# A change to a kernel

A Trainium2 kernel in raw Bass. Each change is traced through the code before it is run; then its result is given, and at the end why.

## The inputs

The reference program's inputs, by name, type and shape:

~~~text
x: float32 [6250, 128]
src: int32 [206250]
dst: int32 [206250]
L0_gnn_W1: float32 [128, 128]
L0_gnn_b1: float32 [128]
L0_gnn_W2: float32 [256, 128]
L0_gnn_b2: float32 [128]
L0_gnn_W3: float32 [128, 128]
L0_gnn_b3: float32 [128]
L1_gnn_we_dst: float32 [128]
L1_gnn_we_src: float32 [128]
L1_gnn_be: float32 []
L1_gnn_w_proj: float32 [128, 128]
L1_gnn_b_proj: float32 [128]
L1_gnn_w1: float32 [256, 128]
L1_gnn_b1: float32 [128]
L1_gnn_w2: float32 [128, 128]
L1_gnn_b2: float32 [128]
L1_gnn_gamma: float32 [128]
L1_gnn_beta: float32 [128]
~~~

## The kernel

This version passes the check below. Parts that the changes do not touch are left out, as marked.

~~~python
import concourse.bass as bass
from concourse import mybir
from contextlib import ExitStack
N = 6250
E = 206250
F = 128
T = 128
# ... lines 8 to 17 stand in the diff
BLOCKS = 2 * HALVES
NP = BLOCKS * 128
LAST = N - (BLOCKS - 2) * 128
TAB = 132
CH = 512
CHUNKS = N // CH
EPS = 1e-5
SLOPE = 0.01
NEG = -1.0e38
assert TILES == PASS * PASSES == ROWS * COLS and PASS == GT * GROUPS
def build(nc, x, src, dst, W1, b1, W2, b2, W3, b3, we_dst, we_src, be, w_proj, b_proj,
# ... lines 29 to 31 left out
    ds = bass.ds
    nc.disable_value_cache = True
    p_tab = nc.dram_tensor("p_tab", (NP, F), fp32, kind="Internal").ap()
# ... lines 35 to 40 stand in the diff
        def sb(name, shape, dt=fp32):
            return ctx.enter_context(nc.sbuf_tensor(name, shape, dt))
# ... lines 43 to 55 stand in the diff
        base = rows[64:65, :].bitcast(i32)
        idx = sb("idx", [128, PASS], i32)
# ... lines 58 to 64 stand in the diff
        bnst, bnmv = sb("bnst", [128, CHUNKS + 1, 6]), sb("bnmv", [128, 2])
        scl, shf, eps = sb("scl", [128, 1]), sb("shf", [128, 1]), sb("eps", [128, 1])
        top = [0]
        def z(shape, dt=fp32):
            n = 1
            for s in shape:
                n *= s
            words = n if dt != bf16 else n // 2
            assert top[0] + words <= ZW
            part = Z[:, top[0]:top[0] + words]
            top[0] += words
            assert top[0] <= ZW, top[0]
            if dt != fp32:
                part = part.bitcast(dt)
            if len(shape) == 2:
                part = part.rearrange("p (a b) -> p a b", a=shape[0])
            if len(shape) == 3:
                part = part.rearrange("p (a b c) -> p a b c", a=shape[0], b=shape[1])
            return part
# ... lines 84 to 88 left out
        xin = [z([2, 128]) for _ in range(2)]
        xTs = [z([256]) for _ in range(2)]
        hTs = [z([256]) for _ in range(2)]
        pqs = [z([2, 256]) for _ in range(2)]
# ... lines 93 to 122 stand in the diff
        xin_in = [sem(f"xin_in{i}") for i in range(2)]
        xt_tr, xt_cp, h_mm, h_ev, pq_mm, pq_ev = (sem(n) for n in ("xt_tr", "xt_cp", "h_mm", "h_ev", "pq_mm", "pq_ev"))
        pq_out = [sem(f"pq_out{i}") for i in range(2)]
        meta_out, cont_out, list_tr, list_ev = sem("meta_out"), sem("cont_out"), sem("list_tr"), sem("list_ev")
        idx_ok = sem("idx_ok")
# ... lines 128 to 144 stand in the diff
            "aff_ok", "n2_st", "n2_tr", "n2_add", "n2_bn", "stat2_ok", "sq2_ok", "nm2_ok"))
        out_done = [sem(f"out_done{i}") for i in range(2)]
        turns = {e: sem(f"turns_{e}") for e in ("pool", "act", "dve", "pe", "sp")}
        def after(eng, s, n):
            if not isinstance(n, int) or n > 0:
                eng.wait_ge(s, n)
        def settle(eng, name):
            eng.sem_inc(turns[name], 1)
        def over(eng, full, stages, width=None, tail=None):
            lag = max(k for k, _ in stages)
            first = 4
            def step(h, p, static):
                for k, f in stages:
                    if static and not 0 <= h - k <= full:
                        continue
                    f(h - k, (p - k) % 2, tail if static and h - k == full else width)
            for h in range(first):
                step(h, h % 2, True)
            assert lag <= first and full % 2 == 0
            with eng.Fori(first // 2, full // 2) as i:
                step(i * 2, 0, False)
                step(i * 2 + 1, 1, False)
            for h in range(full, full + 1 + lag):
                step(h, h % 2, True)
        def groups(eng, stages):
            def a_pass(i, upto=GROUPS):
                for g in range(upto):
                    for k, f in stages:
                        gg, ii = (g - k, i) if g >= k else (g - k + GROUPS, i - 1)
                        if isinstance(i, int) and (ii < 0 or ii >= PASSES):
                            continue
                        f(ii * GROUPS + gg, gg, ii)
            a_pass(0)
            with eng.Fori(1, PASSES) as i:
                a_pass(i)
            a_pass(PASSES, max(k for k, _ in stages))
        def bases(engine, t, n):
            _, got = nc.values_load_multi_w_load_instructions(base[0:1, ds(t, n)], engines=(engine,), min_val=0, max_val=NP - 128)
            return got
        def used2(k, g):
            return k if g == 0 else k - 1
        def ring(g):
            return 2 if g == GROUPS - 1 else g % 2
        block = ctx.enter_context(nc.Block())
# ... lines 189 to 207 stand in the diff
                after(sp, xt_tr, h - 1)
                settle(sp, "sp")
                if w:
                    sp.dma_start(xin[p][0:LAST, 0, :], x[(BLOCKS - 2) * 128:N, :]).then_inc(xin_in[p], 16)
# ... lines 212 to 233 left out
            def windows(i, g):
                at = bases(mybir.EngineType.SP, i * PASS + g * GT, GT)
                after(sp, x_mm, (i - 1) * GROUPS + g + 1)
                settle(sp, "sp")
                for j in range(GT):
                    sp.dma_start(Pwin[:, g * GT + j, :], p_tab[ds(at[j], 128), :]).then_inc(win_in[g], 16)
# ... lines 240 to 246 stand in the diff
                                 meta[k:k + 1, ds(i * (PASS * T) + a * CH, (b - a) * CH)].broadcast_to([128, (b - a) * CH])).then_inc(bc_in[half], 16)
            def first_layer(i):
# ... lines 249 to 255 left out
            with sp.Fori(1, PASSES) as i:
                first_layer(i)
            def store_tab(h, p, w):
                sp.wait_ge(cp_ok, h + 1)
# ... lines 260 to 276 stand in the diff
                if w:
                    sp.dma_start(out[(BLOCKS - 2) * 128:N, :], outs[p][0:LAST, 0, :]).then_inc(out_done[p], 16)
                else:
                    sp.dma_start(out[ds(h * 256, 256), :].rearrange("(b p) f -> p b f", p=128), outs[p]).then_inc(out_done[p], 16)
# ... lines 281 to 284 left out
        def _(pool):
            nc.gpsimd.memset(ident[:, :], 0.0).then_inc(turns["pool"], 1)
# ... lines 287 to 295 stand in the diff
            nc.gpsimd.memset(brow[:, 1, :], 0.0).then_inc(consts, 1)
            pool.wait_ge(turns["pool"], 1)
            nc.gpsimd.affine_select(out=ident[:, :], in_=ident[:, :], compare_op=ALU.not_equal, fill=1.0, base=0,
                                    pattern=[[-1, 128]], channel_multiplier=1).then_inc(consts, 1)
# ... lines 300 to 311 left out
            half = PASS // 2
# ... lines 313 to 320 left out
            def gather_q(i):
                indices(i, 0, [(landed[g], i * 64) for g in range(7)])
                pool.wait_ge(idx_ok, i * 2 + 1)
                for g in range(GROUPS):
# ... lines 325 to 329 left out
                    for j in range(g * GT, g * GT + GT):
                        pool.indirect_dma_start(G[:, j, 0:F], None, q_tab[:, :],
                                                bass.IndirectOffsetOnAxis(ap=idx[:, j:j + 1], axis=0)).then_inc(landed[g], 16)
            gather_q(0)
            with pool.Fori(1, PASSES) as i:
# ... lines 335 to 340 stand in the diff
            def gather_x1(i):
                for s in range(2):
# ... lines 343 to 351 stand in the diff
                                                bass.IndirectOffsetOnAxis(ap=idx[:, u:u + 1], axis=0)).then_inc(rows_landed[s], 16)
            gather_x1(0)
            with pool.Fori(1, PASSES) as i:
# ... lines 355 to 361 stand in the diff
                after(act, pq_mm, h - 1)
                nc.scalar.activation(hTs[p], bank[2 + p][:, 0:256], ACT.Identity, bias=B1).then_inc(h_ev, 1)
            over(act, HALVES - 1, [(0, h_evac)])
            for k, (to, n) in enumerate(((srcT, 0), (relT, 1), (endT, 2))):
                for c in range(0, COLS, 4):
# ... lines 367 to 372 stand in the diff
                nc.scalar.activation(M1[ring(g)], bank[g % 2][:, :], ACT.Relu).then_inc(relu_ok, 1)
            def evac(k, g, i):
# ... lines 375 to 381 stand in the diff
                settle(act, "act")
                nc.scalar.activation(stg[p][:, :], accT[:, ds(h * 256, 256)], ACT.Relu, bias=B3).then_inc(n1_st, 1)
            over(act, HALVES - 1, [(0, bias_relu)])
            act.wait_ge(stat_ok, 1)
            nc.scalar.activation(tmp[:, :], var[:, :], ACT.Sqrt, bias=eps[:, :]).then_inc(sq_ok, 1)
            def keep(h, p, w):
                act.wait_ge(nm_ok, 2 * h + 2)
                settle(act, "act")
                nc.scalar.copy(X[:, ds(h * 2, 2), 0:F], stg[p][:, :].rearrange("p (b f) -> p b f", b=2)).then_inc(cp_ok, 1)
            def keep_t(h, p, w):
                act.wait_ge(n1_t2, h + 1)
                settle(act, "act")
# ... lines 394 to 415 stand in the diff
                nc.scalar.activation(ex[p][:, 0:w], mn[p][:, 0:w], ACT.Exp).then_inc(ex_ok, 1)
            def relu1(c, p, w):
# ... lines 418 to 428 left out
            def affine(h, p, w):
                after(act, n2_tr, h - 1)
                settle(act, "act")
                nc.scalar.activation(stg[p][:, :], H[:, ds(h * 256, 256)], ACT.Identity, bias=shf[:, :], scale=scl[:, :]).then_inc(n2_st, 1)
            over(act, HALVES - 1, [(0, affine)])
            act.wait_ge(stat2_ok, 1)
# ... lines 435 to 441 stand in the diff
                after(pe, xt_cp, h - 1)
                for b in range(2):
                    last = nc.tensor.transpose(bank[p][:, b * 128:(b + 1) * 128], xin[p][:, b, :], ident[:, :])
                last.then_inc(xt_tr, 1)
# ... lines 446 to 449 left out
            def mm_pq(h, p, w):
                pe.wait_ge(h_ev, h + 1)
                after(pe, pq_ev, h - 1)
                for b in range(2):
                    last = nc.tensor.matmul(bank[4 + p][:, b * 256:(b + 1) * 256], hTs[p][:, b * 128:(b + 1) * 128],
# ... lines 455 to 466 left out
            def pre(k, g, i):
# ... lines 468 to 471 left out
                for j in range(GT):
                    o = bank[g % 2][:, j * 128:(j + 1) * 128]
                    nc.tensor.matmul(o, G[:, g * GT + j, 0:F], ident[:, :], start=True, stop=False)
                    last = nc.tensor.matmul(o, Pwin[:, g * GT + j, :], OH[ring(g)][:, j * 128:(j + 1) * 128], start=False, stop=True)
                last.then_inc(x_mm, 1)
            def mm3(k, g, i):
# ... lines 478 to 480 left out
            def tr_s(k, g, i):
                pe.wait_ge(scan_ok, k + 1)
                after(pe, st_ok, used2(k, g))
                for j in range(GT):
                    last = nc.tensor.transpose(bank[4 + g % 2][:, j * 128:(j + 1) * 128], S[ring(g)][:, j * 128:(j + 1) * 128], ident[:, :])
                last.then_inc(s_tr, 1)
            def pick(k, g, i):
                pe.wait_ge(st_ok, k + 1)
                pe.wait_ge(eoh_ok, k + 1)
                after(pe, acc_ok, used2(k, g) * GT)
                for j in range(GT):
# ... lines 492 to 498 stand in the diff
                for b in range(2):
                    last = nc.tensor.transpose(bank[p][:, b * 128:(b + 1) * 128], stg[p][:, b * 128:(b + 1) * 128], ident[:, :])
                last.then_inc(n1_tr, 1)
            over(pe, HALVES - 1, [(0, tr_1)])
            def tr_2(h, p, w):
                pe.wait_ge(nm_ok, 2 * h + 2)
                after(pe, x1t_ok, h - 1)
                for b in range(2):
                    last = nc.tensor.transpose(bank[2 + p][:, b * 128:(b + 1) * 128], stg[p][:, b * 128:(b + 1) * 128], ident[:, :])
                last.then_inc(n1_t2, 1)
# ... lines 509 to 552 stand in the diff
                nc.tensor.matmul(bank[2 + p][:, 0:w], w1s[:, 0, :], ctxb[p][:, 0:w], start=True, stop=False)
                nc.tensor.matmul(bank[2 + p][:, 0:w], w1s[:, 1, :], accT[:, ds(c * CH, w)], start=False, stop=True).then_inc(h1_mm, 1)
            def mm_h2(c, p, w):
                pe.wait_ge(h1_ok, c + 1)
                after(pe, h2_ok, c - 1)
                nc.tensor.matmul(bank[4 + p][:, 0:w], w2s[:, :], h1[p][:, 0:w], start=True, stop=True).then_inc(h2_mm, 1)
            over(pe, CHUNKS, [(0, mm_c), (1, mm_h1), (2, mm_h2)], width=CH, tail=N - CHUNKS * CH)
            def tr_3(h, p, w):
                pe.wait_ge(n2_st, h + 1)
                after(pe, n2_add, h - 1)
                for b in range(2):
                    last = nc.tensor.transpose(bank[p][:, b * 128:(b + 1) * 128], stg[p][:, b * 128:(b + 1) * 128], ident[:, :])
                last.then_inc(n2_tr, 1)
            over(pe, HALVES - 1, [(0, tr_3)])
        @block.vector
        def _(dve):
            v = nc.vector
            done = [0]
            def chain(ins):
# ... lines 572 to 580 stand in the diff
            dve.wait_ge(lists_in, 16 * 8)
            v.tensor_copy(srcF[R], S0[R]).then_inc(prep, 1)
            v.tensor_tensor(rel[R], here, D[R, :, 1:2].broadcast_to([ROWS, COLS, T]), ALU.subtract).then_inc(prep, 1)
            chain(v.tensor_tensor(flag[R], here, before, ALU.not_equal))
# ... lines 585 to 600 left out
            def ev_pq(h, p, w):
                dve.wait_ge(pq_mm, h + 1)
                after(dve, pq_out[p], (h - p) * 16)
                v.tensor_tensor(pqs[p], bank[4 + p][:, :].rearrange("p (b n) -> p b n", b=2),
                                brow[:, :, :].rearrange("p a n -> p (a n)").unsqueeze(1).broadcast_to([128, 2, 256]), ALU.add).then_inc(pq_ev, 1)
            over(dve, HALVES - 1, [(0, cp_x), (2, ev_pq)])
            dve.wait_ge(list_ev, 12)
            dve.wait_ge(rows_in, 16)
# ... lines 609 to 619 stand in the diff
                after(dve, scan_ok, k)
                first = isinstance(k, int) and k == 0
                v.tensor_tensor_scan(out=S[ring(g)], data0=bc[:, 1, g * CH:(g + 1) * CH], data1=bank[2 + g % 2][:, :],
                                     initial=NEG if first else S[ring((g - 1) % GROUPS)][:, CH - 1:CH], op0=ALU.add, op1=ALU.max).then_inc(scan_ok, 1)
            def ends(k, g, i):
# ... lines 625 to 627 left out
            def add_up(j):
                def f(k, g, i):
                    if j == 0:
                        at[0] = bases(mybir.EngineType.DVE, k * GT, GT)
                    win = accT[:, ds(at[0][j], 128)]
                    if j == 0:
                        dve.wait_ge(o_mm, k + 1)
# ... lines 635 to 641 stand in the diff
                    xs = X[:, ds(h * 2, 2), 0:F]
                    v.tensor_tensor(xs, xs, bank[p][:, 0:256].rearrange("p (b f) -> p b f", b=2), ALU.add).then_inc(sem_add, 1)
# ... lines 644 to 676 left out
            def src_logit(h, p, w):
                dve.wait_ge(nm_ok, 2 * h + 2)
                after(dve, ls_ok, 2 * h - 2)
# ... lines 680 to 718 stand in the diff
                dve.wait_ge(cr, 3 * q + 2)
# ... lines 720 to 779 stand in the diff
                after(dve, h1_mm, c - 1)
                v.scalar_tensor_tensor(out=ctxb[p][:, 0:w], in0=ex[p][:, 0:w], scalar=-1.0, in1=mx[p][:, 0:w], op0=ALU.add, op1=ALU.add).then_inc(ctx_ok, 1)
# ... lines 782 to 824 left out
~~~

## The check

Each version is built for the chip and then run in the instruction-level simulator with its race detector on. The run must end, and the outputs must be finite and agree with the reference within bounds. A version can fail by a data race, a semaphore race, a deadlock, NaN or inf, wrong values, a read of memory that it has not written, or a refusal by the build. The simulator fills memory that was never written with NaN and refuses most reads of bytes that still belong to an earlier tile.

## Change 1, to the kernel above

~~~diff
--- before.py
+++ after.py
@@ -8,10 +8,11 @@
 TILES = -(-E // T)
 PASS = 52
 PASSES = TILES // PASS
-LD = 13
 GT = 4
 GROUPS = PASS // GT
 SC = PASS // 2
+HC = SC // 2
+LD = HC
 ROWS = 124
 COLS = TILES // ROWS
 HALVES = 25
@@ -35,6 +36,7 @@
     q_tab = nc.dram_tensor("q_tab", (NP, F), fp32, kind="Internal").ap()
     x1_tab = nc.dram_tensor("x1_tab", (NP, TAB), fp32, kind="Internal").ap()
     meta = nc.dram_tensor("meta", (4, TILES * T), bf16, kind="Internal").ap()
+    ld_d = nc.dram_tensor("ld_d", (1, NP), fp32, kind="Internal").ap()
     cont_d = nc.dram_tensor("cont_d", (1, TILES), fp32, kind="Internal").ap()
     ctx = ExitStack()
     with ctx:
@@ -43,13 +45,14 @@
         def sem(name):
             return ctx.enter_context(nc.semaphore(name))
         ident, iota_n, ones = sb("ident", [128, 128]), sb("iota_n", [128, 128]), sb("ones", [128, 128])
-        iota_p = sb("iota_p", [128, 1])
+        den_row = sb("den_row", [128, 128])
         W1s, W2s, Wpq, W3s = sb("W1s", [128, 128]), sb("W2s", [128, 2, 128]), sb("Wpq", [128, 2, 128]), sb("W3s", [128, 128])
         wprojs, w1s, w2s = sb("wprojs", [128, 128]), sb("w1s", [128, 2, 128]), sb("w2s", [128, 128])
         brow = sb("brow", [128, 2, 128])
         wsrc_row = sb("wsrc_row", [128, 128])
+        wproj0 = sb("wproj0", [128, 128])
         cols = sb("cols", [128, 9])
-        B1, B3, BP, BB1, BB2, GAM, BET, WDST, BE = (cols[:, i:i + 1] for i in range(9))
+        B1, B3, BB1, BB2, GAM, BET, WDST, BE, neg_p = (cols[:, i:i + 1] for i in range(9))
         srcT, relT, endT = sb("srcT", [128, TILES], i32), sb("relT", [128, TILES]), sb("endT", [128, TILES])
         rows = sb("rows", [128, TILES])
         cont = rows[0:1, :]
@@ -58,7 +61,7 @@
         X = sb("X", [128, BLOCKS, TAB])
         accT = sb("accT", [128, NP])
         G = sb("G", [128, PASS, TAB])
-        ZW = 20992
+        ZW = 21760
         Z = sb("Z", [128, ZW])
         stats = sb("stats", [128, BLOCKS, 6])
         mean, var, rstd, nmr, tmp = (sb(n, [128, BLOCKS]) for n in ("mean", "var", "rstd", "nmr", "tmp"))
@@ -93,30 +96,35 @@
         top[0] = 0
         Pwin = z([PASS, 128])
         bc = z([2, PASS * T], bf16)
+        SQ = [z([CH], bf16) for _ in range(3)]
         OH = [z([CH]) for _ in range(3)]
         M1 = [z([CH]) for _ in range(3)]
         S = [z([CH]) for _ in range(3)]
         STs = [z([CH]) for _ in range(3)]
         EOH = [z([GT, 128]) for _ in range(3)]
         top[0] = 0
-        cacc = z([2, NP])
-        H = cacc[:, 0, :]
-        ldbc = z([NP])
+        cacc = z([NP])
+        H = cacc
         z2 = top[0]
-        top[0] = z2 - NP
+        near = z([2, SC * T], bf16)
+        SQ2 = z([HC * T], bf16)
+        OH2 = [z([HC * T]) for _ in range(2)]
+        EQ = [z([HC, 128]) for _ in range(2)]
+        LWd = z([2, SC * SC])
+        Gs = [z([128]) for _ in range(4)]
+        LW = z([2, 128])
+        mts = [z([3, T], bf16) for _ in range(2)]
+        fw, bk, mM, low, lg = (z([T]) for _ in range(5))
+        dif, exd = z([T + 1]), z([T + 1])
+        top[0] = z2
         rec, Y, mn, mx, ex, ctxb, h1 = ([z([CH]) for _ in range(2)] for _ in range(7))
         outs = [z([2, 128]) for _ in range(2)]
         stg = [sb(f"stg{i}", [128, 256]) for i in range(2)]
-        mt = sb("mt", [128, 2, 3, T], bf16)
-        ldE, zE, lgE = sb("ldE", [128, 2, SC]), sb("zE", [128, SC]), sb("lgE", [128, SC])
-        fw, bk, mM = sb("fw", [128, T]), sb("bk", [128, T]), sb("mM", [128, T])
+        lrow = sb("lrow", [128, 2, 256])
         run = sb("run", [128, 2, SC + 1])
         carry = sb("carry", [128, 1])
-        dif, exd = sb("dif", [128, T + 1]), sb("exd", [128, T + 1])
         evr = sb("evr", [128, 2, 2, SC])
-        A = sb("A", [128, 4, 128])
         junk = sb("junk", [128, 4, 128], bf16)
-        cr = sem("cr")
         bank = [ctx.enter_context(nc.psum_tensor(f"bank{i}", [128, 512], fp32)) for i in range(8)]
         weights_in, x_in, lists_in, base_in, rows_in = (sem(n) for n in ("weights_in", "x_in", "lists_in", "base_in", "rows_in"))
         consts, pads, prep = sem("consts"), sem("pads"), sem("prep")
@@ -128,17 +136,18 @@
         landed = [sem(f"landed{g}") for g in range(GROUPS)]
         win_in = [sem(f"win_in{g}") for g in range(GROUPS)]
         bc_in = [sem(f"bc_in{i}") for i in range(2)]
-        oh_ok, x_mm, relu_ok, v_mm, scan_ok, s_tr, st_ok, eoh_ok, o_mm, acc_ok = (sem(n) for n in (
-            "oh_ok", "x_mm", "relu_ok", "v_mm", "scan_ok", "s_tr", "st_ok", "eoh_ok", "o_mm", "acc_ok"))
+        dist_ok, oh_ok, x_mm, relu_ok, v_mm, scan_ok, s_tr, st_ok, eoh_ok, o_mm, acc_ok = (sem(n) for n in (
+            "dist_ok", "oh_ok", "x_mm", "relu_ok", "v_mm", "scan_ok", "s_tr", "st_ok", "eoh_ok", "o_mm", "acc_ok"))
         n1_st, n1_tr, n1_add, n1_bn, stat_ok, sq_ok = (sem(n) for n in ("n1_st", "n1_tr", "n1_add", "n1_bn", "stat_ok", "sq_ok"))
         nm_ok, ls_ok, cp_ok, n1_t2, x1t_ok, ld_mm, ldb_ok, tab_out = (sem(n) for n in (
             "nm_ok", "ls_ok", "cp_ok", "n1_t2", "x1t_ok", "ld_mm", "ldb_ok", "tab_out"))
         cleared = sem("cleared")
         meta_in = [sem(f"meta_in{i}") for i in range(2)]
         rows_landed = [sem(f"rows_landed{i}") for i in range(2)]
-        ld_ok, lg_ok, lg_tr, sc_ok, last_tr, run_ok, run_tr, dif_ok, exp_ok, ev_tr, ev_ok = (sem(n) for n in (
-            "ld_ok", "lg_ok", "lg_tr", "sc_ok", "last_tr", "run_ok", "run_tr", "dif_ok", "exp_ok", "ev_tr", "ev_ok"))
-        a_ok, t_mm, sum_ok = sem("a_ok"), sem("t_mm"), sem("sum_ok")
+        ld_put, lw_tr, lw_ok, near_in, lw_in = sem("ld_put"), sem("lw_tr"), sem("lw_ok"), [sem(f"near_in{i}") for i in range(2)], [sem(f"lw_in{i}") for i in range(2)]
+        sq2_a, oh2_ok, z_ld, z_mm, low_ok, lg_ok, sc_ok, last_tr, run_ok, run_tr, cr, dif_ok, exp_ok, ev_tr, ev_ok = (sem(n) for n in (
+            "sq2_a", "oh2_ok", "z_ld", "z_mm", "low_ok", "lg_ok", "sc_ok", "last_tr", "run_ok", "run_tr", "cr", "dif_ok", "exp_ok", "ev_tr", "ev_ok"))
+        eq_ok, gs_ok, t_mm, sum_ok = sem("eq_ok"), sem("gs_ok"), sem("t_mm"), sem("sum_ok")
         y_ok, c_mm, mm_ok, ex_ok, ctx_ok, h1_mm, h1_ok, h2_mm, h2_ok, bn_ok = (sem(n) for n in (
             "y_ok", "c_mm", "mm_ok", "ex_ok", "ctx_ok", "h1_mm", "h1_ok", "h2_mm", "h2_ok", "bn_ok"))
         aff_ok, n2_st, n2_tr, n2_add, n2_bn, stat2_ok, sq2_ok, nm2_ok = (sem(n) for n in (
@@ -189,19 +198,20 @@
         @block.sync
         def _(sp):
             for to, of in ((W1s[:, :], W1[:, :]), (W2s[:, :, :], W2.rearrange("(a k) n -> k a n", a=2)),
-                           (W3s[:, :], W3[:, :]), (wprojs[:, :], w_proj[:, :]),
+                           (W3s[:, :], W3[:, :]), (wprojs[0:127, :], w_proj[1:128, :]),
+                           (wprojs[127:128, :], b_proj.rearrange("(a n) -> a n", a=1)), (wproj0[:, :], w_proj[0:1, :].broadcast_to([128, 128])),
                            (w1s[:, :, :], w1.rearrange("(a k) n -> k a n", a=2)), (w2s[:, :], w2[:, :]),
                            (brow[:, 0, :], b2.rearrange("(a n) -> a n", a=1).broadcast_to([128, 128])),
                            (wsrc_row[:, :], we_src.rearrange("(a n) -> a n", a=1).broadcast_to([128, 128]))):
                 sp.dma_start(to, of).then_inc(weights_in, 16)
             with nc.allow_non_contiguous_dma(reason="a few vectors"):
-                for to, of in ((B1, b1), (B3, b3), (BP, b_proj), (BB1, bb1), (BB2, bb2), (GAM, gamma),
+                for to, of in ((B1, b1), (B3, b3), (BB1, bb1), (BB2, bb2), (GAM, gamma),
                                (BET, beta), (WDST, we_dst)):
                     sp.dma_start(to, of.rearrange("(n a) -> n a", a=1)).then_inc(weights_in, 16)
                 sp.dma_start(BE, be.rearrange("(n a) -> n a", a=1).broadcast_to([128, 1])).then_inc(weights_in, 16)
                 sp.dma_start(base[:, 0:TILES - 1], dst[0:(TILES - 1) * T].rearrange("(t e) -> e t", e=T)[0:1, :]).then_inc(base_in, 16)
                 sp.dma_start(base[:, TILES - 1:TILES], dst[(TILES - 1) * T:(TILES - 1) * T + 1].rearrange("(a n) -> a n", a=1)).then_inc(base_in, 16)
-            sp.wait_ge(pads, 4)
+            sp.wait_ge(pads, 5)
             sp.dma_start(X[:, 0:BLOCKS - 2, 0:F], x[0:(BLOCKS - 2) * 128, :].rearrange("(b p) f -> p b f", p=128)).then_inc(x_in, 16)
             sp.dma_start(X[0:LAST, BLOCKS - 2, 0:F], x[(BLOCKS - 2) * 128:N, :]).then_inc(x_in, 16)
             def load_x(h, p, w):
@@ -240,7 +250,7 @@
             def spread(i, half):
                 a, b = ((0, 7), (7, GROUPS))[half]
                 after(sp, scan_ok, (i - 1) * GROUPS + b)
-                after(sp, oh_ok, (i - 1) * GROUPS + b)
+                after(sp, dist_ok, (i - 1) * GROUPS + b)
                 settle(sp, "sp")
                 for k in range(2):
                     sp.dma_start(bc[:, k, a * CH:b * CH],
@@ -260,17 +270,31 @@
                 sp.wait_ge(ls_ok, 2 * h + 2)
                 settle(sp, "sp")
                 sp.dma_start(x1_tab[ds(h * 256, 256), :].rearrange("(b p) f -> p b f", p=128), X[:, ds(h * 2, 2), :]).then_inc(tab_out, 16)
-            over(sp, HALVES - 1, [(0, store_tab)])
-            def load_masks(i, s):
+            def store_ld(h, p, w):
+                sp.wait_ge(ldb_ok, h + 1)
+                settle(sp, "sp")
+                sp.dma_start(ld_d[:, ds(h * 256, 256)], lrow[0:1, p, :]).then_inc(ld_put, 16)
+            over(sp, HALVES - 1, [(0, store_tab), (1, store_ld)])
+            sp.wait_ge(ld_put, 16 * HALVES)
+            def load_group(i, s):
                 q = i * 2 + s
                 after(sp, dif_ok, q - 1)
                 settle(sp, "sp")
-                sp.dma_start(mt[0:SC, s], meta[1:4, ds(q * (SC * T), SC * T)].rearrange("k (t e) -> t k e", e=T)).then_inc(meta_in[s], 16)
+                after(sp, sq2_a, 2 * (q - 1))
+                settle(sp, "sp")
+                after(sp, lw_tr, q - 1)
+                settle(sp, "sp")
+                sp.dma_start(mts[s][0:SC], meta[1:4, ds(q * (SC * T), SC * T)].rearrange("k (t e) -> t k e", e=T)).then_inc(meta_in[s], 16)
+                sp.dma_start(near[:, s, :], meta[0:1, ds(q * (SC * T), SC * T)].broadcast_to([128, SC * T])).then_inc(near_in[s], 16)
+                for c in range(2):
+                    at = bases(mybir.EngineType.SP, q * SC + c * HC, HC)
+                    for j in range(HC):
+                        sp.dma_start(LW[c * HC + j:c * HC + j + 1, s, :], ld_d[0:1, ds(at[j], 128)]).then_inc(lw_in[s], 16)
             for s in range(2):
-                load_masks(0, s)
+                load_group(0, s)
             with sp.Fori(1, PASSES) as i:
                 for s in range(2):
-                    load_masks(i, s)
+                    load_group(i, s)
             def store_out(h, p, w):
                 sp.wait_ge(nm2_ok, 2 * h + 2)
                 settle(sp, "sp")
@@ -287,9 +311,10 @@
             nc.gpsimd.memset(D[:, :, :], -1).then_inc(pads, 1)
             nc.gpsimd.memset(S0[:, :, :], 0).then_inc(pads, 1)
             nc.gpsimd.memset(X[:, BLOCKS - 2:BLOCKS, :], 0.0).then_inc(pads, 1)
-            nc.gpsimd.memset(X[:, 0:BLOCKS - 2, F:TAB], 0.0).then_inc(pads, 1)
+            nc.gpsimd.memset(X[:, 0:BLOCKS - 2, F + 1:TAB], 0.0).then_inc(pads, 1)
+            nc.gpsimd.memset(X[:, 0:BLOCKS - 2, F:F + 1], 1.0).then_inc(pads, 1)
             nc.gpsimd.iota(iota_n[:, :], pattern=[[1, 128]], base=0, channel_multiplier=0, allow_small_or_imprecise_dtypes=True).then_inc(consts, 1)
-            nc.gpsimd.iota(iota_p[:, :], pattern=[[0, 1]], base=0, channel_multiplier=1, allow_small_or_imprecise_dtypes=True).then_inc(consts, 1)
+            nc.gpsimd.iota(neg_p, pattern=[[0, 1]], base=0, channel_multiplier=-1, allow_small_or_imprecise_dtypes=True).then_inc(consts, 1)
             nc.gpsimd.memset(ones[:, :], 1.0).then_inc(consts, 1)
             nc.gpsimd.memset(eps[:, :], EPS).then_inc(consts, 1)
             nc.gpsimd.memset(run[:, :, :], NEG).then_inc(consts, 1)
@@ -335,6 +360,7 @@
                 gather_q(i)
             pool.wait_ge(acc_ok, TILES)
             nc.gpsimd.memset(cacc, 0.0).then_inc(cleared, 1)
+            nc.gpsimd.memset(LWd, 0.0).then_inc(cleared, 1)
             for g in range(GROUPS):
                 pool.wait_ge(landed[g], 64 * PASSES)
             pool.wait_ge(tab_out, 16 * HALVES)
@@ -343,9 +369,9 @@
                     indices(i, s, [(rows_landed[s], i * (16 * SC))])
                     pool.wait_ge(idx_ok, (i + PASSES) * 2 + s + 1)
                     for j in range(SC):
-                        if j % 13 == 0:
-                            after(pool, t_mm, (i - 1) * PASS + s * SC + j + 13)
-                            after(pool, lg_ok, 2 * (i * 2 + s - 1))
+                        if j % HC == 0:
+                            after(pool, gs_ok, (i - 1) * PASS + s * SC + j + HC)
+                            after(pool, z_mm, i * 2 + s - 1)
                             settle(pool, "pool")
                         u = s * SC + j
                         pool.indirect_dma_start(G[:, u, :], None, x1_tab[:, :],
@@ -355,7 +381,7 @@
                 gather_x1(i)
         @block.scalar
         def _(act):
-            act.wait_ge(weights_in, 16 * 17)
+            act.wait_ge(weights_in, 16 * 18)
             act.wait_ge(consts, 7)
             def h_evac(h, p, w):
                 act.wait_ge(h_mm, h + 1)
@@ -367,6 +393,14 @@
                     w = min(4, COLS - c)
                     act.wait_ge(list_tr, n * COLS + c + w)
                     nc.scalar.copy(to[:, c * ROWS:(c + w) * ROWS], bank[6 + (n * 4 + c // 4) % 2][:, 0:w * ROWS]).then_inc(list_ev, 1)
+            def distance(k, g, i):
+                act.wait_ge(bc_in[0 if g < 7 else 1], i * 32 + 32)
+                after(act, oh_ok, k - 1)
+                nc.scalar.activation(SQ[ring(g)], bc[:, 0, g * CH:(g + 1) * CH], ACT.Square, bias=neg_p).then_inc(dist_ok, 1)
+            def one_hot(k, g, i):
+                act.wait_ge(dist_ok, k + 1)
+                after(act, x_mm, k - 1)
+                nc.scalar.activation(OH[ring(g)], SQ[ring(g)], ACT.Relu, bias=ones[:, 0:1], scale=-1.0).then_inc(oh_ok, 1)
             def relu(k, g, i):
                 act.wait_ge(x_mm, k + 1)
                 after(act, v_mm, k - 1)
@@ -375,7 +409,7 @@
                 act.wait_ge(s_tr, k + 1)
                 after(act, o_mm, k - 1)
                 nc.scalar.copy(STs[ring(g)], bank[4 + g % 2][:, :]).then_inc(st_ok, 1)
-            groups(act, [(0, relu), (3, evac)])
+            groups(act, [(0, distance), (1, relu), (0, one_hot), (4, evac)])
             act.wait_ge(acc_ok, TILES)
             def bias_relu(h, p, w):
                 after(act, n1_tr, h - 1)
@@ -394,22 +428,60 @@
                 nc.scalar.copy(accT[:, ds(h * 256, 256)], bank[2 + p][:, 0:256]).then_inc(x1t_ok, 1)
             def keep_ld(h, p, w):
                 act.wait_ge(ld_mm, h + 1)
+                after(act, ld_put, (h - 1) * 16)
                 settle(act, "act")
-                nc.scalar.activation(ldbc[:, ds(h * 256, 256)], bank[4 + p][:, 0:256], ACT.Identity, bias=BE).then_inc(ldb_ok, 1)
+                nc.scalar.activation(lrow[0:1, p, :], bank[4 + p][0:1, 0:256], ACT.Identity, bias=BE[0:1, :]).then_inc(ldb_ok, 1)
             over(act, HALVES - 1, [(0, keep), (0, keep_t), (1, keep_ld)])
-            def weights(i, s):
-                q = i * 2 + s
+            def near_hot(q, s, c):
+                i = 2 * q + c
+                if c == 0:
+                    act.wait_ge(near_in[s], (q - s) * 8 + 16)
+                after(act, oh2_ok, i)
+                nc.scalar.activation(SQ2, near[:, s, c * HC * T:(c + 1) * HC * T], ACT.Square, bias=neg_p).then_inc(sq2_a, 1)
+                act.wait_ge(sq2_a, i + 1)
+                after(act, z_ld, (q - 1) * SC + (c + 1) * HC)
+                nc.scalar.activation(OH2[c], SQ2, ACT.Relu, bias=ones[:, 0:1], scale=-1.0).then_inc(oh2_ok, 1)
+            def spread_windows(q, s):
+                act.wait_ge(lw_tr, q + 1)
+                after(act, z_ld, (q - 1) * SC)
+                nc.scalar.copy(LWd[:, s, 0:SC * SC:SC + 1], bank[7][:, 64:64 + SC]).then_inc(lw_ok, 1)
+            def weights(q, s):
+                act.wait_ge(z_mm, q + 1)
+                after(act, lg_ok, q)
+                nc.scalar.mul(low[0:SC, :], bank[4 + s][0:SC, 0:T], SLOPE).then_inc(low_ok, 1)
                 act.wait_ge(dif_ok, q + 1)
                 after(act, ev_tr, q)
                 nc.scalar.activation(exd[0:SC, :], dif[0:SC, :], ACT.Exp).then_inc(exp_ok, 1)
                 act.wait_ge(ev_tr, q + 1)
                 after(act, sum_ok, (q - 1) * SC)
+                after(act, gs_ok, (q - 1) * SC)
                 nc.scalar.copy(evr[:, s], bank[7][:, 0:2 * SC].rearrange("p (a t) -> p a t", a=2)).then_inc(ev_ok, 1)
-            for s in range(2):
-                weights(0, s)
-            with act.Fori(1, PASSES) as i:
+            def scale_rows(q, s, j):
+                t = q * SC + j
+                u = (s * SC + j) % 4
+                if j == 0:
+                    act.wait_ge(ev_ok, q + 1)
+                after(act, t_mm, t - 3)
+                nc.scalar.activation(Gs[u], G[:, s * SC + j, 1:F + 1], ACT.Copy, scale=evr[:, s, 0, j:j + 1]).then_inc(gs_ok, 1)
+            def second(i, last=False):
                 for s in range(2):
-                    weights(i, s)
+                    q = i * 2 + s
+                    more = not (last and s == 1)
+                    weights(q, s)
+                    for j in range(SC):
+                        scale_rows(q, s, j)
+                        if more and j == 0:
+                            spread_windows(q + 1, 1 - s)
+                        if more and j in (1, HC + 1):
+                            near_hot(q + 1, 1 - s, j // HC)
+            act.wait_ge(cleared, 3)
+            spread_windows(0, 0)
+            near_hot(0, 0, 0)
+            near_hot(0, 0, 1)
+            second(0)
+            with act.Fori(1, PASSES - 1) as i:
+                second(i)
+            second(PASSES - 1, last=True)
             def expo(c, p, w):
                 act.wait_ge(mm_ok, c + 1)
                 after(act, ctx_ok, c - 1)
@@ -435,7 +507,7 @@
             nc.scalar.activation(tmp[:, :], var[:, :], ACT.Sqrt, bias=eps[:, :]).then_inc(sq2_ok, 1)
         @block.tensor
         def _(pe):
-            pe.wait_ge(weights_in, 16 * 17)
+            pe.wait_ge(weights_in, 16 * 18)
             pe.wait_ge(consts, 7)
             def tr_x(h, p, w):
                 pe.wait_ge(xin_in[p], (h - p) * 8 + 16)
@@ -492,7 +564,7 @@
                     last = nc.tensor.matmul(bank[6 + g % 2][:, j * 128:(j + 1) * 128], STs[ring(g)][:, j * 128:(j + 1) * 128],
                                             EOH[ring(g)][:, j, :], start=True, stop=True)
                 last.then_inc(o_mm, 1)
-            groups(pe, [(0, pre), (1, mm3), (3, tr_s), (4, pick)])
+            groups(pe, [(0, pre), (1, mm3), (3, tr_s), (5, pick)])
             def tr_1(h, p, w):
                 pe.wait_ge(n1_st, h + 1)
                 after(pe, n1_add, h - 1)
@@ -509,44 +581,73 @@
             def mm_ld(h, p, w):
                 pe.wait_ge(x1t_ok, h + 1)
                 after(pe, ldb_ok, h - 1)
-                nc.tensor.matmul(bank[4 + p][:, 0:256], WDST.broadcast_to([128, 128]), accT[:, ds(h * 256, 256)], start=True, stop=True).then_inc(ld_mm, 1)
+                settle(pe, "pe")
+                nc.tensor.matmul(bank[4 + p][0:1, 0:256], WDST, accT[:, ds(h * 256, 256)], start=True, stop=True).then_inc(ld_mm, 1)
             over(pe, HALVES - 1, [(0, tr_2), (1, mm_ld)])
-            def softmax_tr(i, s):
+            def tr_windows(q, s):
+                pe.wait_ge(lw_in[s], (q - s) * (8 * SC) + 16 * SC)
+                after(pe, lw_ok, q)
+                settle(pe, "pe")
+                nc.tensor.transpose(bank[7][:, 64:64 + SC], LW[0:SC, s, :], ident[0:SC, 0:SC]).then_inc(lw_tr, 1)
+            def dst_logit(q, s, j):
+                if j == 0:
+                    pe.wait_ge(lw_ok, q + 1)
+                    after(pe, dif_ok, q - 1)
+                if j % HC == 0:
+                    pe.wait_ge(oh2_ok, 2 * q + j // HC + 1)
+                nc.tensor.matmul(bank[4 + s][0:SC, 0:T], LWd[:, s, j * SC:(j + 1) * SC], OH2[j // HC][:, j % HC * T:(j % HC + 1) * T],
+                                 start=(j == 0), stop=False).then_inc(z_ld, 1)
+            def softmax_mm(i, s):
                 q = i * 2 + s
-                pe.wait_ge(lg_ok, 2 * q + 2)
-                after(pe, dif_ok, q)
-                nc.tensor.transpose(bank[4][0:SC, 0:T], lgE[:, :], ident[:, :]).then_inc(lg_tr, 1)
-                pe.wait_ge(sc_ok, 3 * q + 2)
+                pe.wait_ge(rows_landed[s], (i + 1) * (16 * SC))
+                nc.tensor.matmul(bank[4 + s][0:SC, 0:T], G[:, s * SC:(s + 1) * SC, F + 1], ident[:, :], start=False, stop=True).then_inc(z_mm, 1)
+                pe.wait_ge(sc_ok, 3 * q + 1)
+                after(pe, run_ok, 2 * q)
                 settle(pe, "pe")
-                nc.tensor.matmul(bank[5][0:1, 0:SC], fw[0:SC, T - 1:T], ident[0:SC, 0:SC], start=True, stop=True).then_inc(last_tr, 1)
+                nc.tensor.matmul(bank[6][0:1, 0:SC], fw[0:SC, T - 1:T], ident[0:SC, 0:SC], start=True, stop=True).then_inc(last_tr, 1)
                 pe.wait_ge(run_ok, 2 * q + 2)
+                after(pe, cr, 3 * q)
                 settle(pe, "pe")
-                nc.tensor.matmul(bank[6][0:SC, 0:1], run[0:1, s, 0:SC], ones[0:1, 0:1], start=True, stop=True).then_inc(run_tr, 1)
+                nc.tensor.matmul(bank[6][0:SC, 64:65], run[0:1, s, 0:SC], ones[0:1, 0:1], start=True, stop=True).then_inc(run_tr, 1)
                 pe.wait_ge(exp_ok, q + 1)
                 after(pe, ev_ok, q)
                 settle(pe, "pe")
                 nc.tensor.transpose(bank[7][:, 0:SC], exd[0:SC, 0:T], ident[0:SC, 0:SC])
                 nc.tensor.matmul(bank[7][:, SC:2 * SC], exd[0:SC, T:T + 1].broadcast_to([SC, 128]), ident[0:SC, 0:SC],
                                  start=True, stop=True).then_inc(ev_tr, 1)
-            def sums(i, s, j):
-                t = i * PASS + s * SC + j
+            def sums(q, s, j):
+                t = q * SC + j
                 u = (s * SC + j) % 4
-                pe.wait_ge(a_ok, t + 1)
+                pe.wait_ge(gs_ok, t + 1)
+                if j % HC == 0:
+                    pe.wait_ge(eq_ok, 2 * q + j // HC + 1)
                 after(pe, sum_ok, t - 3)
-                nc.tensor.matmul(bank[u][:, 0:128], G[:, s * SC + j, 0:F], A[:, u, :], start=True, stop=True)
-                nc.tensor.matmul(bank[u][:, 128:256], ones[:, :], A[:, u, :], start=True, stop=True).then_inc(t_mm, 1)
-            def second(i):
+                nc.tensor.matmul(bank[u][:, 0:128], Gs[u], EQ[j // HC][:, j % HC, :], start=True, stop=True).then_inc(t_mm, 1)
+            def second(i, last=False):
                 for s in range(2):
-                    softmax_tr(i, s)
+                    q = i * 2 + s
+                    more = not (last and s == 1)
+                    softmax_mm(i, s)
                     for j in range(SC):
-                        sums(i, s, j)
+                        sums(q, s, j)
+                        if more and j == 0:
+                            tr_windows(q + 1, 1 - s)
+                        if more and j >= 3:
+                            dst_logit(q + 1, 1 - s, j - 3)
+                    for j in range(SC - 3, SC):
+                        if more:
+                            dst_logit(q + 1, 1 - s, j)
+            tr_windows(0, 0)
+            for j in range(SC):
+                dst_logit(0, 0, j)
             second(0)
-            with pe.Fori(1, PASSES) as i:
+            with pe.Fori(1, PASSES - 1) as i:
                 second(i)
+            second(PASSES - 1, last=True)
             def mm_c(c, p, w):
-                pe.wait_ge(y_ok, 2 * c + 2)
-                after(pe, mm_ok, c - 1)
-                nc.tensor.matmul(bank[p][:, 0:w], wprojs[:, :], Y[p][:, 0:w], start=True, stop=True).then_inc(c_mm, 1)
+                after(pe, y_ok, 2 * c - 2)
+                nc.tensor.matmul(bank[p][:, 0:w], wprojs[:, :], cacc[:, ds(c * CH, w)], start=True, stop=True)
+                nc.tensor.matmul(bank[6 + p][:, 0:w], den_row[:, :], cacc[:, ds(c * CH, w)], start=True, stop=True).then_inc(c_mm, 1)
             def mm_h1(c, p, w):
                 pe.wait_ge(ctx_ok, c + 1)
                 after(pe, h1_ok, c - 1)
@@ -572,9 +673,11 @@
                 done[0] += 1
                 ins.then_inc(turns["dve"], 1)
                 dve.wait_ge(turns["dve"], done[0])
-            dve.wait_ge(weights_in, 16 * 17)
+            dve.wait_ge(weights_in, 16 * 18)
             dve.wait_ge(consts, 7)
             v.tensor_copy(Wpq[:, 1, :], W2s[:, 1, :])
+            v.tensor_tensor(wprojs[0:127, :], wprojs[0:127, :], wproj0[0:127, :], ALU.subtract)
+            v.tensor_scalar(den_row[:, :], neg_p.broadcast_to([128, 128]), -127.0, None, ALU.is_equal)
             v.tensor_tensor(Wpq[:, 0, :], W2s[:, 0, :], W2s[:, 1, :], ALU.subtract).then_inc(prep, 1)
             R = slice(0, ROWS)
             here, before, next_ = D[R, :, 1:T + 1], D[R, :, 0:T], D[R, :, 2:T + 2]
@@ -609,11 +712,6 @@
             dve.wait_ge(base_in, 32)
             dve.wait_ge(cleared, 1)
             at = {}
-            def one_hot(k, g, i):
-                half = 0 if g < 7 else 1
-                dve.wait_ge(bc_in[half], i * 32 + 32)
-                after(dve, x_mm, k - 1)
-                v.tensor_scalar(OH[ring(g)], bc[:, 0, g * CH:(g + 1) * CH], iota_p[:, :], None, ALU.is_equal).then_inc(oh_ok, 1)
             def scan(k, g, i):
                 dve.wait_ge(v_mm, k + 1)
                 after(dve, s_tr, k - 1)
@@ -635,7 +733,7 @@
                     after(dve, acc_ok, k * GT + j)
                     v.tensor_tensor(win, win, bank[6 + g % 2][:, j * 128:(j + 1) * 128], ALU.add).then_inc(acc_ok, 1)
                 return f
-            groups(dve, [(0, one_hot), (5, add_up(0)), (2, scan), (5, add_up(1)), (3, ends), (5, add_up(2)), (5, add_up(3))])
+            groups(dve, [(6, add_up(0)), (2, scan), (6, add_up(1)), (4, ends), (6, add_up(2)), (6, add_up(3))])
             def add_to_x(sem_tr, sem_add):
                 def f(h, p, w):
                     dve.wait_ge(sem_tr, h + 1)
@@ -680,39 +778,30 @@
                 for b in range(2):
                     v.scalar_tensor_tensor(out=junk[:, 2 * p + b, :], in0=stg[p][:, b * 128:(b + 1) * 128], scalar=1.0, in1=wsrc_row[:, :],
                                            op0=ALU.mult, op1=ALU.mult,
-                                           accum_out=X[:, ds(h * 2 + b, 1), F:F + 1].rearrange("p a b -> p (a b)")).then_inc(ls_ok, 1)
+                                           accum_out=X[:, ds(h * 2 + b, 1), F + 1:F + 2].rearrange("p a b -> p (a b)")).then_inc(ls_ok, 1)
             over(dve, HALVES - 1, [(0, normalise), (1, src_logit)])
-            def dst_logit(q, s, j, at):
-                t = q * SC + j
-                a = at[j % LD]
-                after(dve, ld_ok, t - 3)
-                v.scalar_tensor_tensor(out=junk[:, (s * SC + j) % 4, :], in0=iota_n[:, :], scalar=relT[:, ds(t, 1)], in1=ldbc[:, ds(a, 128)],
-                                       op0=ALU.is_equal, op1=ALU.mult, accum_out=ldE[:, s, j:j + 1]).then_inc(ld_ok, 1)
             def softmax(i, s):
                 q = i * 2 + s
-                dve.wait_ge(rows_landed[s], (i + 1) * (16 * SC))
-                dve.wait_ge(ld_ok, (q + 1) * SC)
-                after(dve, lg_tr, q)
-                v.tensor_tensor(zE[:, :], G[:, s * SC:(s + 1) * SC, F], ldE[:, s, :], ALU.add).then_inc(lg_ok, 1)
-                dve.wait_ge(lg_ok, 2 * q + 1)
-                v.scalar_tensor_tensor(out=lgE[:, :], in0=zE[:, :], scalar=SLOPE, in1=zE[:, :], op0=ALU.mult, op1=ALU.max).then_inc(lg_ok, 1)
-                dve.wait_ge(lg_tr, q + 1)
+                logits = bank[4 + s][0:SC, 0:T]
+                starts, finishes, others = (mts[s][0:SC, k, :] for k in range(3))
+                dve.wait_ge(low_ok, q + 1)
+                after(dve, dif_ok, q)
+                v.tensor_tensor(lg[0:SC, :], logits, low[0:SC, :], ALU.max).then_inc(lg_ok, 1)
+                dve.wait_ge(lg_ok, q + 1)
                 dve.wait_ge(meta_in[s], i * 16 + 16)
                 after(dve, last_tr, q)
-                logits = bank[4][0:SC, 0:T]
-                starts, finishes, others = (mt[0:SC, s, k, :] for k in range(3))
-                v.tensor_tensor_scan(out=fw[0:SC, :], data0=starts, data1=logits, initial=NEG, op0=ALU.add, op1=ALU.max).then_inc(sc_ok, 1)
-                v.tensor_tensor_scan(out=bk[0:SC, ::-1], data0=finishes[:, ::-1], data1=logits[:, ::-1], initial=NEG, op0=ALU.add, op1=ALU.max).then_inc(sc_ok, 1)
+                v.tensor_tensor_scan(out=fw[0:SC, :], data0=starts, data1=lg[0:SC, :], initial=NEG, op0=ALU.add, op1=ALU.max).then_inc(sc_ok, 1)
+                v.tensor_tensor_scan(out=bk[0:SC, ::-1], data0=finishes[:, ::-1], data1=lg[0:SC, ::-1], initial=NEG, op0=ALU.add, op1=ALU.max).then_inc(sc_ok, 1)
                 after(dve, run_tr, q - 1)
                 v.tensor_copy(run[0:1, s, 0:1], run[0:1, 1 - s, SC:SC + 1]).then_inc(run_ok, 1)
+                dve.wait_ge(last_tr, q + 1)
+                dve.wait_ge(run_ok, 2 * q + 1)
+                v.tensor_tensor_scan(out=run[0:1, s, 1:SC + 1], data0=cont[:, ds(q * SC, SC)], data1=bank[6][0:1, 0:SC],
+                                     initial=run[0:1, s, 0:1], op0=ALU.add, op1=ALU.max).then_inc(run_ok, 1)
                 dve.wait_ge(sc_ok, 3 * q + 2)
                 v.tensor_tensor(mM[0:SC, :], fw[0:SC, :], bk[0:SC, :], ALU.max).then_inc(sc_ok, 1)
-                dve.wait_ge(last_tr, q + 1)
-                dve.wait_ge(run_ok, 2 * q + 1)
-                v.tensor_tensor_scan(out=run[0:1, s, 1:SC + 1], data0=cont[:, ds(q * SC, SC)], data1=bank[5][0:1, 0:SC],
-                                     initial=run[0:1, s, 0:1], op0=ALU.add, op1=ALU.max).then_inc(run_ok, 1)
                 dve.wait_ge(run_tr, q + 1)
-                v.tensor_tensor(carry[0:SC, :], bank[6][0:SC, 0:1], starts[:, 0:1], ALU.add).then_inc(cr, 1)
+                v.tensor_tensor(carry[0:SC, :], bank[6][0:SC, 64:65], starts[:, 0:1], ALU.add).then_inc(cr, 1)
                 dve.wait_ge(cr, 3 * q + 1)
                 dve.wait_ge(sc_ok, 3 * q + 3)
                 v.scalar_tensor_tensor(out=mM[0:SC, :], in0=others, scalar=carry[0:SC, :], in1=mM[0:SC, :], op0=ALU.add, op1=ALU.max).then_inc(cr, 1)
@@ -720,60 +809,45 @@
                 after(dve, exp_ok, q)
                 v.tensor_tensor(dif[0:SC, T:T + 1], carry[0:SC, :], mM[0:SC, 0:1], ALU.subtract).then_inc(cr, 1)
                 dve.wait_ge(cr, 3 * q + 3)
-                v.tensor_tensor(dif[0:SC, 0:T], logits, mM[0:SC, :], ALU.subtract).then_inc(dif_ok, 1)
-            def weigh(q, s, j):
-                t = q * SC + j
-                if j == 0:
-                    dve.wait_ge(ev_ok, q + 1)
-                after(dve, t_mm, t - 3)
-                v.tensor_scalar(A[:, (s * SC + j) % 4, :], iota_n[:, :], relT[:, ds(t, 1)], evr[:, s, 0, j:j + 1],
-                                ALU.is_equal, ALU.mult).then_inc(a_ok, 1)
+                v.tensor_tensor(dif[0:SC, 0:T], lg[0:SC, :], mM[0:SC, :], ALU.subtract).then_inc(dif_ok, 1)
+            def columns(q, c):
+                after(dve, t_mm, (q - 1) * SC + (c + 1) * HC)
+                v.tensor_tensor(EQ[c], iota_n[:, :].unsqueeze(1).broadcast_to([128, HC, 128]),
+                                relT[:, ds(q * SC + c * HC, HC)].unsqueeze(2).broadcast_to([128, HC, 128]), ALU.is_equal).then_inc(eq_ok, 1)
             def sum_up(q, s, j, at):
                 t = q * SC + j
-                a = at[j % LD]
-                win = cacc[:, :, ds(a, 128)]
+                win = cacc[:, ds(at[j % LD], 128)]
                 dve.wait_ge(t_mm, t + 1)
                 after(dve, sum_ok, t)
-                v.scalar_tensor_tensor(out=win, in0=win, scalar=evr[:, s, 1, j:j + 1],
-                                       in1=bank[(s * SC + j) % 4][:, 0:256].rearrange("p (a n) -> p a n", a=2),
+                v.scalar_tensor_tensor(out=win, in0=win, scalar=evr[:, s, 1, j:j + 1], in1=bank[(s * SC + j) % 4][:, 0:128],
                                        op0=ALU.mult, op1=ALU.add).then_inc(sum_ok, 1)
-            def second(i, last=False):
+            def second(i):
                 for s in range(2):
                     q = i * 2 + s
                     softmax(i, s)
-                    for j in range(SC + 2):
-                        if j < SC:
-                            weigh(q, s, j)
-                            if not (last and s == 1):
-                                if j % LD == 0:
-                                    ahead = bases(mybir.EngineType.DVE, (q + 1) * SC + j, LD)
-                                dst_logit(q + 1, 1 - s, j, ahead)
-                        if j >= 2:
-                            if (j - 2) % LD == 0:
-                                here = bases(mybir.EngineType.DVE, q * SC + j - 2, LD)
-                            sum_up(q, s, j - 2, here)
-            dve.wait_ge(ldb_ok, HALVES)
+                    columns(q, 0)
+                    for j in range(SC):
+                        if j % LD == 0:
+                            here = bases(mybir.EngineType.DVE, q * SC + j, LD)
+                        sum_up(q, s, j, here)
+                        if j == 1:
+                            columns(q, 1)
             dve.wait_ge(ls_ok, BLOCKS)
             dve.wait_ge(cleared, 2)
-            for j in range(SC):
-                if j % LD == 0:
-                    ahead = bases(mybir.EngineType.DVE, j, LD)
-                dst_logit(0, 0, j, ahead)
             second(0)
-            with dve.Fori(1, PASSES - 1) as i:
+            with dve.Fori(1, PASSES) as i:
                 second(i)
-            second(PASSES - 1, last=True)
             def ratio(c, p, w):
-                settle(dve, "sp")
-                v.reciprocal(rec[p][:, 0:w], cacc[:, 1, ds(c * CH, w)]).then_inc(y_ok, 1)
+                dve.wait_ge(c_mm, c + 1)
+                after(dve, mm_ok, c - 1)
+                v.reciprocal(rec[p][:, 0:w], bank[6 + p][:, 0:w]).then_inc(y_ok, 1)
                 dve.wait_ge(y_ok, 2 * c + 1)
-                after(dve, c_mm, c - 1)
-                v.tensor_tensor(Y[p][:, 0:w], cacc[:, 0, ds(c * CH, w)], rec[p][:, 0:w], ALU.mult).then_inc(y_ok, 1)
+                v.tensor_tensor(Y[p][:, 0:w], bank[p][:, 0:w], rec[p][:, 0:w], ALU.mult).then_inc(y_ok, 1)
             def signs(c, p, w):
-                dve.wait_ge(c_mm, c + 1)
+                dve.wait_ge(y_ok, 2 * c + 2)
                 after(dve, ctx_ok, c - 1)
-                v.tensor_scalar(mx[p][:, 0:w], bank[p][:, 0:w], BP, 0.0, ALU.add, ALU.max)
-                v.tensor_scalar(mn[p][:, 0:w], bank[p][:, 0:w], BP, 0.0, ALU.add, ALU.min).then_inc(mm_ok, 1)
+                v.tensor_scalar(mx[p][:, 0:w], Y[p][:, 0:w], 0.0, None, ALU.max)
+                v.tensor_scalar(mn[p][:, 0:w], Y[p][:, 0:w], 0.0, None, ALU.min).then_inc(mm_ok, 1)
             def elu(c, p, w):
                 dve.wait_ge(ex_ok, c + 1)
                 dve.wait_ge(mm_ok, c + 1)
~~~

### Trace

1. The diff in order.
   - Constants: `HC`=13, `LD`=HC; new DRAM `ld_d`.
   - SBUF: `den_row`, `wproj0`, `lrow` new; `neg_p` replaces `BP` in `cols`; `ZW` 21760; `SQ` in the first layout; `near`, `SQ2`, `OH2`, `EQ`, `LWd`, `Gs`, `LW`, `mts` and others in the second; `cacc` becomes one row set.
   - Semaphores: `dist_ok`, `ld_put`, `lw_tr`, `lw_ok`, `near_in`, `lw_in`, `sq2_a`, `oh2_ok`, `z_ld`, `z_mm`, `low_ok`, `eq_ok`, `gs_ok`.
   - SP: weights 18, pads 5, `store_ld`, `load_group`.
   - Pool: table column F set to 1.0, `neg_p`, `LWd` clear, gather waits.
   - ACT: `distance`, `one_hot`, `keep_ld`, `near_hot`, `spread_windows`, `weights`, `scale_rows`.
   - PE: `pick` at lag 5, `mm_ld` one row, `tr_windows`, `dst_logit`, `softmax_mm`, `sums`, `mm_c` on banks p and 6+p.
   - DVE: `den_row`, the folded `wprojs`, `softmax`, `columns`, `sum_up`, `ratio`, `signs`.

2. Numbers: TILES=1612, PASSES=31, SC=26, GROUPS=13, HALVES=25, BLOCKS=50, NP=6400, CHUNKS=12. First Z layout: 6656+6656+768+6144+1536=21760 words, exactly ZW. Second: 6400+3328+832+3328+3328+1352+512+256+384+640+258=20618. Third: 6400+7168+512=14080. Outside Z, the additions are 512+512+2048 B and Z grows by 3072 B, 6144 in all. Removed are 1536+416+1536+1032+2048+4=6572 B. The total shrinks, so space closes.

3. Does the squared one-hot hold in bf16? Zero gives 0 exactly, and any nonzero integer distance gives at least 1, so `Relu(1 - SQ)` is 1 or 0. `neg_p` is column 8 of `cols`, written by Pool's iota and covered by `consts` ≥ 7, since it replaces the old iota one for one. `distance` for k waits on `oh_ok` k-1 with three SQ slots, stricter than reuse needs. This closes.

4. `LWd[:, s, 0:676:27]` has 26 elements, 0 to 675, so block j has its logit window in column j and zeros elsewhere. The zeros come from `memset(LWd, 0.0)`, and ACT waits `cleared` ≥ 3. Writing group q+1 waits `z_ld` ≥ 26q, which is every matmul of group q-1, the previous user of that half.

5. Can the second layer lock? At PE tile j=3, `dst_logit(q+1, ..., 0)` needs `oh2_ok` 2(q+1)+1, produced by ACT after scale row 1. At PE j=16 it needs the second half, produced after scale row 14; scale row 14 needs `t_mm` for local tile 10, long past. SP's load for q+1 needs `dif_ok` q, `sq2_a` 2q and `lw_tr` q, all from group q-1. The last group skips all work ahead. DVE's `columns(q,1)` comes after two sums and waits on the previous group's 26 products. No cycle appears.

6. Gather reuse: pass i, half s waits `gs_ok` for the 13 old rows and `z_mm` ≥ 2i+s-1, which is the column read of group 2(i-1)+s. That is the right group. Bank 4+s is restarted for q+1 after `dif_ok` q, so group q-1 has finished reading. Bank 6's two small products are separated by `run_ok` and `cr`. Bank 7 columns 64:90 are copied by ACT before the later `exp_ok` that lets PE write the bank again.

7. Column F should be the denominator's 1.0. `memset(X[:, 0:BLOCKS - 2, F:F + 1], 1.0)` reaches blocks 0 to 47. Block 48 gets `memset(X[:, BLOCKS - 2:BLOCKS, :], 0.0)`, and the printed writers of X touch only 0:F and F+1. Yet nodes 6144 to 6249 are real (LAST=106). Their edges add to the numerator and nothing to partition 127 of `cacc`. About 1.7 % of sources are affected if they are evenly spread, so many nodes would get a small denominator. On the printed lines this is a value fault, which could show only at the final comparison.

8. The output stage now starts on PE. The old `mm_c` began with `pe.wait_ge(y_ok, 2 * c + 2)`, which could only pass after DVE had finished every `sum_up`. The new one has `after(pe, y_ok, 2 * c - 2)`, which is no wait for c=0 and c=1. What then orders its write to `bank[p]`?

9. By hand, last pass i=30, s=1, q=61. Tile t=61·26+j, so j=22..25 are tiles 1608..1611, with u=(26+j)%4 = 0, 1, 2, 3. `sum_up` of 1608 reads `bank[0][:, 0:128]`, and 1609 reads `bank[1]`. PE's last `sums`, t=1611, waits `after(pe, sum_ok, t - 3)`, that is `sum_ok` ≥ 1608: tiles 0..1607 are finished, and 1608 is not covered. PE then has no `dst_logit` left (`more` is False) and goes to `over(pe, CHUNKS, ...)`.

10. At h=0, `mm_c(0)` writes `bank[0][:, 0:512]` without any wait. DVE's read for tile 1608 waits only `t_mm` ≥ 1609 and `sum_ok` ≥ 1608, so the same event releases both sides. At h=1, `mm_c(1)` writes `bank[1]`, against the read of tile 1609, and precedes `mm_h1(0)`, whose `ctx_ok` wait would have ordered it. The `over` helper adds no wait. The read of `bank[0]` and the write are on different engines at the same bytes. The Trainium skill's PSUM page says that a TensorE write against a VectorE access to one bank and quadrant is a collision which the hardware does not arbitrate.

11. Does the read of `cacc` in `mm_c` race as well? Chunks 0 and 1 cover columns 0..1023. If the list is sorted by destination, as the windows suggest, tiles 1608..1611 write near column 6230 and up. Chunk 2 waits `y_ok` ≥ 2, which follows all sums on DVE. The SBUF side is thus probably disjoint, and the PSUM banks carry the fault.

12. Weighing: the folded projection relies on normalised rows summing to zero, which the two-step norm suggests. Two faults stand. The missing ones in block 48 could show only when outputs are compared. The unordered write of bank 0 against the sum of tile 1608 is met during the run by the race detector. No wait on any schedule covers it, so a data race is the forecast.

Verdict before the run: it fails with a data race (chance of passing: 4 in 100).

### Result

The version failed with a semaphore race.

~~~text
SemaphoreRace: Activation (I-5442) waits for semaphore $181 ld_put >= 16, which can be met by SP (I-1997) (incremented it to 16) and also by SP (I-2004) (incremented it to 32): on hardware the wait may pass after either.
~~~

## Trying a fix

The message concerns ACT's wait in `keep_ld`: at h=2 the new `after(act, ld_put, (h - 1) * 16)` asks for 16, meaning store 0. SP issues store 1 once `ldb_ok` reaches 2, before `keep_ld(2)`. Both DMAs (I-1997 to 16, I-2004 to 32) increment `ld_put`, and neither waits for the other, so store 1 can supply increments while store 0 still reads `lrow` slot 0. A repair here is one count per slot: `ld_put[p]` ≥ (h-p)*8, with final totals 16*13 and 16*12. The next store on a slot follows that wait. The other printed slot counts (`near_in`, `lw_in`, `meta_in`) are already split. Two faults from the trace are mended too: step 7's block-48 ones, and steps 8 to 10's unordered `mm_c`, by `sum_ok` ≥ TILES.

~~~diff
--- before.py
+++ after.py
@@ -145,5 +145,5 @@
         meta_in = [sem(f"meta_in{i}") for i in range(2)]
         rows_landed = [sem(f"rows_landed{i}") for i in range(2)]
-        ld_put, lw_tr, lw_ok, near_in, lw_in = sem("ld_put"), sem("lw_tr"), sem("lw_ok"), [sem(f"near_in{i}") for i in range(2)], [sem(f"lw_in{i}") for i in range(2)]
+        ld_put, lw_tr, lw_ok, near_in, lw_in = [sem(f"ld_put{i}") for i in range(2)], sem("lw_tr"), sem("lw_ok"), [sem(f"near_in{i}") for i in range(2)], [sem(f"lw_in{i}") for i in range(2)]
         sq2_a, oh2_ok, z_ld, z_mm, low_ok, lg_ok, sc_ok, last_tr, run_ok, run_tr, cr, dif_ok, exp_ok, ev_tr, ev_ok = (sem(n) for n in (
             "sq2_a", "oh2_ok", "z_ld", "z_mm", "low_ok", "lg_ok", "sc_ok", "last_tr", "run_ok", "run_tr", "cr", "dif_ok", "exp_ok", "ev_tr", "ev_ok"))
@@ -274,7 +274,8 @@
                 sp.wait_ge(ldb_ok, h + 1)
                 settle(sp, "sp")
-                sp.dma_start(ld_d[:, ds(h * 256, 256)], lrow[0:1, p, :]).then_inc(ld_put, 16)
+                sp.dma_start(ld_d[:, ds(h * 256, 256)], lrow[0:1, p, :]).then_inc(ld_put[p], 16)
             over(sp, HALVES - 1, [(0, store_tab), (1, store_ld)])
-            sp.wait_ge(ld_put, 16 * HALVES)
+            for p in range(2):
+                sp.wait_ge(ld_put[p], 16 * ((HALVES + 1 - p) // 2))
             def load_group(i, s):
                 q = i * 2 + s
@@ -311,7 +312,7 @@
             nc.gpsimd.memset(D[:, :, :], -1).then_inc(pads, 1)
             nc.gpsimd.memset(S0[:, :, :], 0).then_inc(pads, 1)
-            nc.gpsimd.memset(X[:, BLOCKS - 2:BLOCKS, :], 0.0).then_inc(pads, 1)
-            nc.gpsimd.memset(X[:, 0:BLOCKS - 2, F + 1:TAB], 0.0).then_inc(pads, 1)
-            nc.gpsimd.memset(X[:, 0:BLOCKS - 2, F:F + 1], 1.0).then_inc(pads, 1)
+            nc.gpsimd.memset(X[:, BLOCKS - 2:BLOCKS, 0:F], 0.0).then_inc(pads, 1)
+            nc.gpsimd.memset(X[:, :, F + 1:TAB], 0.0).then_inc(pads, 1)
+            nc.gpsimd.memset(X[:, :, F:F + 1], 1.0).then_inc(pads, 1)
             nc.gpsimd.iota(iota_n[:, :], pattern=[[1, 128]], base=0, channel_multiplier=0, allow_small_or_imprecise_dtypes=True).then_inc(consts, 1)
             nc.gpsimd.iota(neg_p, pattern=[[0, 1]], base=0, channel_multiplier=-1, allow_small_or_imprecise_dtypes=True).then_inc(consts, 1)
@@ -429,5 +430,5 @@
             def keep_ld(h, p, w):
                 act.wait_ge(ld_mm, h + 1)
-                after(act, ld_put, (h - 1) * 16)
+                after(act, ld_put[p], (h - p) * 8)
                 settle(act, "act")
                 nc.scalar.activation(lrow[0:1, p, :], bank[4 + p][0:1, 0:256], ACT.Identity, bias=BE[0:1, :]).then_inc(ldb_ok, 1)
@@ -645,4 +646,5 @@
                 second(i)
             second(PASSES - 1, last=True)
+            pe.wait_ge(sum_ok, TILES)
             def mm_c(c, p, w):
                 after(pe, y_ok, 2 * c - 2)
~~~

Each `lrow` slot now has its own count, and its next store waits for the ACT write behind that wait, so no uncounted increment can intervene. `pads` still totals 5, `sum_ok` totals 1612, and the three X fills are disjoint. One more semaphore is allocated, which should fit. The run stopped early in the second phase, so a later race, wrong values or a fault in left-out lines may still appear. A pass is somewhat likelier than not. Chance of passing: 66 in 100.

The patched version passed the check.

The run confirms that the check passes with the three mends together; no chip was tried, and no hunk was tested alone. The split of `ld_put` cures the reported race. The `sum_ok` wait gives up only starting `mm_c` beside the last sums. The cause calls step 7 a fault, which no run showed. It says "SP issues store 1 once `ldb_ok` reaches 2, before `keep_ld(2)`": SP can issue it before, but nothing orders it so.

## Why change 1 failed

The deciding rule is in the Trainium skill's DMA page: two DMAs in flight on one semaphore can fill the count before the first has landed, so each in-flight slot needs its own. Before the change ACT wrote the logits into `ldbc` in SBUF, each chunk to columns of its own, and no printed DMA read them. By that page, a chip could let ACT overwrite a slot of `lrow` still being read, and put wrong logits in `ld_d`.

The trace in hindsight. No step tested `ld_put`; step 1 only listed it, and steps 5 and 6 began at the second layer. Setting `.then_inc(ld_put, 16)` beside `after(act, ld_put, (h - 1) * 16)` and running h=0, 1, 2 would have shown it.

Steps 8 to 10 found a missing order on bank 0 that the printed lines bear out, but it comes later in the run, and step 12 wrongly ranked it as met first. The patched version covers it with `pe.wait_ge(sum_ok, TILES)`; no run reported that race.

Step 3 called the wait on `oh_ok` stricter than reuse needs. `ring(g)` alternates slots 0 and 1 for the first twelve groups, so from g=2 to g=11 `distance` for k overwrites the slot that `one_hot` of k-2 read, and `oh_ok` ≥ k-1 is exactly what reuse needs. The wait is enough, but it has no slack there.

Step 7's claim about column F of block 48 stays unproven as a failure of this check. The patched version fills that column with ones. Parts of the Pool code and of the X writers are left out, and the printed lines do not show whether they write the ones or the bounds absorb the loss.

To carry over. When a change adds a double-buffered DMA store, run the reuse wait for the first three trips and ask whether two stores can be outstanding on the semaphore it counts. If they can, and the later store is not ordered after the wait, a threshold that counts only the earlier store does not show that its slot is free. A wait for the total of all the stores issued, as in `sp.wait_ge(ld_put, 16 * HALVES)`, is sound on a shared count.
